# A change to a kernel

A Trainium2 kernel in raw Bass for eight cores. Each change is traced through the code before it is run; then its result is given, and at the end why.

## The inputs

From the reference program:

~~~python
kernel_name = 'mk_pixart_seq_d4_seqx_r4_17e43a'
~~~

The reference program's inputs, by name, type and shape, before any split over the cores:

~~~text
x: float32 [4, 512, 256]
cond_1024: float32 [4, 256]
ctx_1024: float32 [4, 64, 256]
L0_xcond_w_ada: float32 [256, 2304]
L0_xcond_b_ada: float32 [2304]
L0_xcond_w_qkv: float32 [256, 768]
L0_xcond_b_qkv: float32 [768]
L0_xcond_w_so: float32 [256, 256]
L0_xcond_b_so: float32 [256]
L0_xcond_w_q: float32 [256, 256]
L0_xcond_b_q: float32 [256]
L0_xcond_w_kv: float32 [256, 512]
L0_xcond_b_kv: float32 [512]
L0_xcond_w_co: float32 [256, 256]
L0_xcond_b_co: float32 [256]
L0_xcond_w_m1: float32 [256, 2048]
L0_xcond_b_m1: float32 [2048]
L0_xcond_w_m2: float32 [1024, 256]
L0_xcond_b_m2: float32 [256]
L1_xcond_Wq: float32 [256, 256]
L1_xcond_bq: float32 [256]
L1_xcond_Wkv: float32 [256, 512]
L1_xcond_bkv: float32 [512]
L1_xcond_Wp: float32 [256, 256]
L1_xcond_bp: float32 [256]
L1_xcond_Wss_q: float32 [256, 512]
L1_xcond_bss_q: float32 [512]
L1_xcond_Wss_kv: float32 [256, 512]
L1_xcond_bss_kv: float32 [512]
L2_xcond_W_mod: float32 [256, 1536]
L2_xcond_b_mod: float32 [1536]
L2_xcond_W_qkv: float32 [256, 768]
L2_xcond_b_qkv: float32 [768]
L2_xcond_W_proj: float32 [256, 256]
L2_xcond_b_proj: float32 [256]
L2_xcond_W_qc: float32 [256, 256]
L2_xcond_b_qc: float32 [256]
L2_xcond_W_kvc: float32 [256, 512]
L2_xcond_b_kvc: float32 [512]
L2_xcond_W_cproj: float32 [256, 256]
L2_xcond_b_cproj: float32 [256]
L2_xcond_W_mlp1: float32 [256, 1024]
L2_xcond_b_mlp1: float32 [1024]
L2_xcond_W_mlp2: float32 [1024, 256]
L2_xcond_b_mlp2: float32 [256]
L3_xcond_adaln_w: float32 [256, 1536]
L3_xcond_adaln_b: float32 [1536]
L3_xcond_qkv_w: float32 [256, 768]
L3_xcond_qkv_b: float32 [768]
L3_xcond_sa_proj_w: float32 [256, 256]
L3_xcond_sa_proj_b: float32 [256]
L3_xcond_q_w: float32 [256, 256]
L3_xcond_q_b: float32 [256]
L3_xcond_kv_w: float32 [256, 512]
L3_xcond_kv_b: float32 [512]
L3_xcond_ca_proj_w: float32 [256, 256]
L3_xcond_ca_proj_b: float32 [256]
L3_xcond_fc1_w: float32 [256, 1024]
L3_xcond_fc1_b: float32 [1024]
L3_xcond_fc2_w: float32 [1024, 256]
L3_xcond_fc2_b: float32 [256]
~~~

## The kernel

This version passes the check below. Parts that the changes do not touch are left out, as marked.

~~~python
from contextlib import ExitStack
import concourse.bass as bass
import concourse.mybir as mybir
F32 = mybir.dt.float32
F32R = mybir.dt.float32r
ALU = mybir.AluOpType
ACT = mybir.ActivationFunctionType
AX = mybir.AxisListType
P = 128
B, SEQ, C = 4, 512, 256
CORES = 8
HALVES = CORES // B
OWN = SEQ // HALVES
LC = 64
H, D = 16, 16
CH = C // P
LANES = 2
L = SEQ // LANES
TT = L // P
ST = SEQ // P
HC = H // CH
HID = 1024
MC = HID // P
SHIFT = 64
TOPK = 16
SCALE = D ** -0.5
PAD = 1024
BANK = PAD // 2
RP = 8
GROUPS, GH = 4, 4
RT = 4
RK = 4
PIECES = GH * L // BANK
HP = GH // PIECES
PICKED = GROUPS // CH
LOWEST = -3.4028234e38
MODS = [("L0_xcond_w_ada", "L0_xcond_b_ada", 9), ("L1_xcond_Wss_q", "L1_xcond_bss_q", 2),
        ("L1_xcond_Wss_kv", "L1_xcond_bss_kv", 2), ("L2_xcond_W_mod", "L2_xcond_b_mod", 6),
        ("L3_xcond_adaln_w", "L3_xcond_adaln_b", 6)]
NMOD = sum(n for _, _, n in MODS)
SOURCE = [(w, i) for w, _, n in MODS for i in range(n)]
SCALES = [1, 4, 7, 9, 11, 14, 17, 20, 23]
GATES = [2, 5, 8, 15, 18, 21, 24]
FIRST_MODS = 2
ROUND = 4
ROWS = P // ROUND
MOD_GROUPS = {"early": (FIRST_MODS, 9), "late": (9, NMOD)}
COLS = [("L0_xcond_b_qkv", 4), ("L0_xcond_b_q", 2), ("L0_xcond_b_kv", 2), ("L0_xcond_b_m1", 16),
# ... lines 49 to 51 left out
NCOL = sum(k for _, k in COLS)
SITES = [
# ... lines 54 to 76 left out
SELF, CROSS, MLP = ("win", "full"), ("topk", "cross"), ("swiglu", "gelu")
LOADS = {"win": 4, "full": 4, "topk": 5, "cross": 5, "swiglu": 3, "gelu": 3}
KEYS = {"win": P, "full": SEQ, "topk": LC, "cross": LC}
ONE_LANE = ("self3", "cross3", "mlp3")
def lanes(site):
    return range(1 if site["name"] in ONE_LANE else LANES)
BLOCKS_AT_ONCE = {"swiglu": 1, "gelu": 2}
DOWN = 4
def down_blocks(i):
    return range(i * MC // DOWN, (i + 1) * MC // DOWN)
def cuts(site):
    return TT if site["name"] in ONE_LANE and site["kind"] != "full" else 1
def rounds(group):
    lo, hi = MOD_GROUPS[group]
    return [range(v, min(v + ROUND, hi)) for v in range(lo, hi, ROUND)]
def segments(vecs):
    runs = []
    for v in vecs:
        w, i = SOURCE[v]
        if runs and runs[-1][0] == w:
            runs[-1][3] += 1
        else:
            runs.append([w, i, v, 1])
    return runs
def weight_pieces(site):
    up = CH * (2 * HID if site["kind"] == "swiglu" else HID)
    return [(a_, a_ + PAD) for lo, hi in ((0, up), (16 * C, 24 * C)) for a_ in range(lo, hi, PAD)]
def projected(si, lane):
    s = SITES[si]
    if s["kind"] in CROSS:
        return ("q",)
    return ("q", "k", "v") if lane in lanes(s) else ("k", "v")
def units_of_tile(si):
    return H * KEYS[SITES[si]["kind"]] // BANK
def core_units(site):
    return [(u, g) for u in lanes(site) for g in range(GROUPS)]
def last_core_values(si):
    full = [sj for sj in range(si) if SITES[sj]["kind"] == "full"][-1:]
    return [("core values", sj, u, GROUPS - 1, ST - 1) for sj in full for u in lanes(SITES[sj])]
def site_number(name):
    return [s["name"] for s in SITES].index(name)
def last_mlp(si):
    return [s["name"] for s in SITES[:si] if s["kind"] in MLP][-1]
def last_user_of_weights(site):
    same = [s for s in SITES[:site_number(site["name"])] if (s["kind"] in MLP) == (site["kind"] in MLP)]
    back = 1 if site["kind"] in MLP else 2
    return same[-back] if len(same) >= back else None
COSTS = {
# ... lines 125 to 128 left out
    "q": (("tensor", 1.75), ("scalar", 0.75)), "q full": (("tensor", 1.75), ("scalar", 0.75), ("vector", 0.85)),
    "k": (("tensor", 1.75), ("scalar", 0.75)), "k full": (("tensor", 1.75), ("scalar", 0.75), ("vector", 0.85)),
    "v": (("tensor", 1.75), ("vector", 0.65)),
    "blocks 0": (("vector", 2.2),), "blocks 1": (("scalar", 3.3),),
    "scores": (("tensor", 0.9), ("vector", 1.25)), "scores topk": (("tensor", 0.9), ("scalar", 0.5)),
    "select": (("vector", 1.15),), "shift": (("pool", 2.1),),
    "exp": (("scalar", 0.6),), "exp topk": (("scalar", 1.2), ("pool", 1.25)),
    "probs": (("tensor", 0.45), ("scalar", 0.5)), "values": (("tensor", 0.46),), "o4": (("scalar", 0.5),),
    "split": (("tensor", 0.45), ("vector", 0.55)), "output": (("tensor", 0.25), ("scalar", 0.28)),
    "out": (("tensor", 0.9), ("vector", 0.36)), "out gated": (("tensor", 0.9), ("vector", 0.75)),
    "down": (("tensor", 0.65),), "out mlp": (("tensor", 0.65), ("vector", 0.75)),
    "context stats": (("vector", 0.5), ("pool", 0.7)), "context norm": (("vector", 0.35),),
    "context turn": (("tensor", 0.25), ("scalar", 0.5)),
    "context keys": (("tensor", 0.65), ("scalar", 0.45), ("vector", 1.25)),
    "context values": (("tensor", 0.9), ("vector", 0.45)),
    "up swiglu": (("tensor", 1.35), ("scalar", 0.45), ("vector", 1.2)),
    "up gelu": (("tensor", 1.35), ("scalar", 0.9), ("vector", 1.3)),
# ... lines 146 to 160 left out
def cut(cost):
    return tuple((engine, round(0.5 * us + 0.1, 2)) for engine, us in cost)
HAND_OVER = 0.2
TABLES = {"exp": "exp", "exp topk": "exp", "core scores": "exp", "up swiglu": "silu", "up gelu": "gelu"}
TABLE_LOAD = 1.3
PAUSE, COLD = 2.0, 3.4
ARRIVAL = {"x0": 4, "x1": 6, "self0": 10, "early": 16, "context": 17, "cross0": 19, "mlp0": 27,
           "late0": 31, "late1": 34}
ENGINES = ("tensor", "scalar", "vector", "pool", "sync")
SLOTS = {"bank": 8, "pr": RP, "pT": RT, "o": 2, "rk": RK, "up": 2}
LANE_STAGES = ("stats", "norm", "bias", "turn in", "q", "k", "v", "store", "blocks", "scores", "select", "shift", "exp",
               "probs", "values", "o4", "split", "output", "up", "down", "out", "back", "gather")
UNIT_STAGES = ("scores", "select", "shift", "exp", "probs", "values")
AHEAD = {"self0": (85, 83), "cross0": (20, 0), "mlp0": (-20, -40), "cross1": (140, 80), "self2": (30, -100),
         "cross2": (-600, -80), "mlp2": (-90, 0), "self3": (-100, 0)}
AHEAD_BY_STAGE = {"mods": {"early": 60, "late": -900}, "context turn": {"cross1": -300, "cross3": -300},
# ... lines 177 to 179 left out
AHEAD_OF_ALL = {"stats": 40, "norm": 40, "turn in": 80, "q": -7, "k": 200, "v": -20, "scores": 30, "select": 100,
                "exp": 50, "probs": -22, "values": -40, "o4": -50, "output": -19, "down": -10, "out": -20,
                "gather": -4, "mods": 40}
class Schedule:
    def __init__(self):
        self.parts, self.needs, self.takes, self.leaves, self.table = {}, {}, {}, {}, {}
    def add(self, stage, cost, needs=(), takes=(), leaves=(), at_last=()):
        self.parts[stage] = COSTS[cost] if isinstance(cost, str) else cost
        self.table[stage] = TABLES.get(cost)
        for k in range(len(self.parts[stage])):
            self.needs[stage, k] = list(needs) if k == 0 else [(stage, k - 1)]
            if k == len(self.parts[stage]) - 1:
                self.needs[stage, k] += at_last
            self.takes[stage, k] = [(pool, who) for pool, who, part in takes if part == k]
            self.leaves[stage, k] = [(pool, who) for pool, who, part in leaves if part % len(self.parts[stage]) == k]
    def cost(self, stage, k):
        return self.parts[stage][k][1]
    def run(self):
        for part, needs in self.needs.items():
            self.needs[part] = list(dict.fromkeys(n if isinstance(n[0], tuple) else (n, len(self.parts[n]) - 1)
                                                  for n in needs))
        after = {part: [] for part in self.needs}
        for part, needs in self.needs.items():
            for n in needs:
                after[n].append(part)
        way, left = {}, {part: len(a_) for part, a_ in after.items()}
# ... lines 206 to 214 left out
        first = {}
        for part in way:
            what, si, *k = part[0]
            name = SITES[si]["name"]
            first[part] = way[part]
            if what in UNIT_STAGES:
                first[part] = way[("scores", si, *k[:3]), 0] - 0.01 * sum(k[1:3])
            first[part] += AHEAD_OF_ALL.get(what, 0)
            if what in LANE_STAGES:
                first[part] += AHEAD.get(name, (0, 0))[k[0]]
# ... lines 225 to 229 left out
        self.slot, self.before, self.order = {}, {}, {e: [] for e in ENGINES}
# ... lines 231 to 275 left out
def program_order():
    plan = Schedule()
    add = plan.add
    loaded = {"self0", "cross0", "mlp0"}
    for si, s in enumerate(SITES):
# ... lines 281 to 308 left out
    for si, s in enumerate(SITES):
        name, kind = s["name"], s["kind"]
# ... lines 311 to 319 left out
        before = [sj for sj in range(si) if SITES[sj]["kind"] in CROSS][-1:] if kind in CROSS else []
        if kind in CROSS:
# ... lines 322 to 334 left out
        if kind in MLP:
# ... lines 336 to 341 left out
        for u in range(LANES):
# ... lines 343 to 391 left out
            for t in range(TT):
                tile = (si, u, t)
                for part in range(per_tile):
                    unit = (si, u, t, part)
                    topk = " topk" if kind == "topk" else ""
                    keys = [("blocks", si, u, part * CH // per_tile)] if kind == "win" else [("context keys", si)]
                    add(("scores", *unit), "scores" + topk,
                        needs=[("q", si, u) if cuts(s) == 1 else ("q", si, u, t)] + keys,
                        takes=[("bank", ("scores", *unit), 0), ("pr", unit, 0)],
                        leaves=[("bank", ("scores", *unit), 1)])
                    ready = ("scores", *unit)
                    if topk:
                        for step in range(TOPK // 4):
# ... lines 405 to 415 left out
                        takes=[("bank", ("o", *tile), 0)], leaves=[("pT", unit, 0)])
# ... lines 417 to 481 left out
class Signal:
    def __init__(self, sem, known, step=1):
        self.sem, self.known, self.step = sem, known or {}, step
        self.order = {}
    def mark(self, event):
        assert event not in self.order, event
        self.order[event] = len(self.order) + 1
        return self.step
    def at(self, event):
        return self.step * self.known.get(event, 1)
    def all_of(self, events):
        return max(self.at(event) for event in events)
    def so_far(self):
        return self.step * len(self.order)
def build(nc, a, out, known):
    plan = program_order()
    order, before = plan.order, plan.before
    ctx = ExitStack()
    with ctx:
        starts = {}
        def sb(name, shape):
            starts[name] = nc.sbuf_base
            return ctx.enter_context(nc.sbuf_tensor(name, shape, F32))
        def over(name, like, shape, dt=F32, skip=0):
            return nc.alloc_sbuf_tensor_at(name, shape, dt, offset=starts[like] + skip)
# ... lines 507 to 511 left out
        qT = sb("qT", [P, LANES, CH, L])
        kT = sb("kT", [P, LANES, CH, L])
# ... lines 514 to 517 left out
        arena = sb("arena", [P, 2 * GROUPS * GH * SEQ])
        def in_arena(name, shape, dt, part, skip=0):
            return nc.alloc_sbuf_tensor_at(name, shape, dt, offset=start + part * half_bytes + skip)
        lane_bytes = half_bytes // LANES
        kd = [in_arena(f"kd{u}", [P, CH, HC, L], F32, 0, u * lane_bytes) for u in range(LANES)]
        hid = [in_arena(f"hid{u}", [P, MC, L], F32R, 0, u * lane_bytes) for u in range(LANES)]
        hid_low = [in_arena(f"hid_low{u}", [P, MC, L], F32R, 0, u * lane_bytes + lane_bytes // 2)
                   for u in range(LANES)]
# ... lines 526 to 533 left out
        gate_bias = {"early": in_arena("gate_bias_early", [P, 3, C], F32, 1, half_bytes // 4 + CH * 9 * C * 4),
                     "late": over("gate_bias_late", "q_parts", [P, 4, C])}
        rk = over("rk", "k_parts", [P, RK, BANK])
        kc = sb("kc", [P, CH, HC, LC])
        vp = sb("vp", [P, ST, H, 2 * D])
        pr = sb("pr", [P, RP, BANK])
        pT = sb("pT", [P, RT, BANK // P, P])
# ... lines 541 to 550 left out
        kTc = sb("kTc", [P, CH, LC])
        vc = sb("vc", [P, H // 2, 2, 2 * D])
        ident = sb("ident", [P, P])
        mask = sb("mask", [P, HC])
        brow = sb("brow", [P, P])
        bcol = sb("bcol", [P, P])
        mod_rows = sb("mod_rows", [P, 2, P])
        mod_bias = sb("mod_bias", [P, 2, P])
        modT = sb("modT", [P, NMOD * CH])
        stats = sb("stats", [P, 2, TT, 6])
# ... lines 561 to 569 left out
        pads = [ctx.enter_context(nc.psum_tensor(f"pad{i}", [P, PAD], F32)) for i in range(4)]
        nm_dram = nc.dram_tensor("maxima_rows", (2, 2, GH * L), F32, kind="Internal").ap()
        q_dram = nc.dram_tensor("stack_queries", (HC, D, 2, SEQ), F32, kind="Internal").ap()
        k_dram = nc.dram_tensor("stack_keys", (2, HC, D, 2, SEQ), F32, kind="Internal").ap()
        mod_dram = nc.dram_tensor("modulation_rows", (NMOD * C,), F32, kind="Internal").ap()
# ... lines 575 to 580 left out
        STACK = 4 * D
        MR = STACK + 2
        signals = {}
        def signal(name, step=1):
            sem = ctx.enter_context(nc.semaphore(name))
            signals[name] = Signal(sem, known.get(name), step)
            return signals[name]
# ... lines 588 to 633 left out
        def column(name, i):
            return bcol[:, col_of[name] + i:col_of[name] + i + 1]
        def modulation(vec, c):
            return modT[:, vec * CH + c:vec * CH + c + 1]
        def mod_event(vec):
            if vec < FIRST_MODS:
                return vector, ("modulation", "first")
            return pool, ("modulation", "early" if vec < MOD_GROUPS["early"][1] else "late")
        def cols(bank, n):
            first = bank % 2 * BANK
            return pads[bank // 2][:, first:first + n * C].rearrange("p (a b) -> p a b", a=n)
        def whole(bank):
            return pads[bank // 2][:, bank % 2 * BANK:(bank % 2 + 1) * BANK]
        bank_of = {who: i for (pool, who), i in plan.slot.items() if pool == "bank"}
# ... lines 648 to 652 left out
        def pr_read(who):
            if who[0] != "core scores":
                return "turned probs", who
            _, sj, u, g, e = who
            return "core values", sj, u, g, e // PIECES
# ... lines 658 to 661 left out
            def load_lane(u):
                sp.dma_start(x[:, u], a["x"][u * L:(u + 1) * L, :].rearrange("(t p) c -> p t c", p=P)) \
                    .then_inc(load_x[u].sem, load_x[u].mark("x"))
            def load_mods(dst, vecs, ld):
                for w, i, v, n in segments(vecs):
                    o = (v - vecs[0]) * C
                    sp.dma_start(dst[:, :, o:o + n * C],
                                 a[w][:, i * C:(i + n) * C].rearrange("(c p) n -> p c n", p=P)) \
                        .then_inc(ld.sem, ld.mark(v))
# ... lines 671 to 678 left out
                def w(dst, src):
                    sp.dma_start(dst, src).then_inc(ld.sem, ld.mark((s["name"], len(ld.order))))
                def row(dst, src):
                    w(dst, src.unsqueeze(0).broadcast_to([P, C]))
# ... lines 683 to 695 left out
            def load_mod_biases(group):
                lo, hi = MOD_GROUPS[group]
                if group == "late":
                    sp.wait_ge(tensor.sem, tensor.at(("mod rows", "late", (len(rounds("late")) - 1) // 2 * 2)))
                for i, v in enumerate(v for v in GATES if lo <= v < hi):
                    ld = load_mod_bias[group]
                    sp.dma_start(gate_bias[group][:, i, :], a["modulation_biases"][v * C:(v + 1) * C].unsqueeze(0)
                                 .broadcast_to([P, C])).then_inc(ld.sem, ld.mark(("gate", v)))
                sp.dma_start(mod_bias[0:(hi - lo) * CH, list(MOD_GROUPS).index(group), :],
                             a["modulation_biases"][lo * C:hi * C].rearrange("(k p) -> k p", p=P)) \
                    .then_inc(load_mod_bias[group].sem, load_mod_bias[group].mark("rows"))
            def load_made_mods(group):
                lo, hi = MOD_GROUPS[group]
                g = list(MOD_GROUPS).index(group)
                n = (hi - lo) * CH
                for r in range(len(rounds(group)))[-2:]:
                    sp.wait_ge(mod_out[r % 2].sem, mod_out[r % 2].at((group, r)))
                sp.dma_start(mod_rows[0:n, g, :], mod_dram[lo * C:hi * C].rearrange("(k p) -> k p", p=P)) \
                    .then_inc(load_mod_rows[group].sem, load_mod_rows[group].mark("rows"))
                for v in [v for v in GATES if lo <= v < hi]:
                    sp.dma_start(gates[:, GATES.index(v), :],
                                 mod_dram[v * C:(v + 1) * C].unsqueeze(0).broadcast_to([P, C])) \
                        .then_inc(load_gates[group].sem, load_gates[group].mark(v))
# ... lines 719 to 794 left out
        def _(gp):
            gp.memset(ident[:, :], 0.0).then_inc(pool.sem, pool.mark("ident 0"))
            gp.memset(mask[:, :], 1.0).then_inc(pool.sem, pool.mark("mask 1"))
            gp.memset(half[:, :], -0.5).then_inc(pool.sem, pool.mark("half"))
            gp.wait_ge(pool.sem, pool.at("half"))
# ... lines 800 to 802 left out
            gp.affine_select(out=mask[:, :], in_=mask[:, :], compare_op=ALU.is_ge, fill=0.0, base=0,
                             pattern=[[-D, HC]], channel_multiplier=1) \
                .then_inc(pool.sem, pool.mark("mask low"))
            gp.wait_ge(pool.sem, pool.at("mask low"))
            gp.affine_select(out=mask[:, :], in_=mask[:, :], compare_op=ALU.is_ge, fill=0.0, base=D - 1,
                             pattern=[[D, HC]], channel_multiplier=-1) \
                .then_inc(pool.sem, pool.mark("mask"))
            gp.wait_ge(pool.sem, pool.at("mask"))
            gp.memset(vp[:, :, :, D:2 * D], 1.0).then_inc(pool.sem, pool.mark("ones"))
            gp.memset(vc[:, :, :, :], 0.0).then_inc(pool.sem, pool.mark("vc 0"))
            gp.wait_ge(pool.sem, pool.at("vc 0"))
            for e in range(2):
                gp.memset(vc[e * LC:(e + 1) * LC, :, e, D:2 * D], 1.0) \
                    .then_inc(pool.sem, pool.mark("vc" if e else "vc half"))
                gp.wait_ge(pool.sem, pool.at("vc" if e else "vc half"))
            def bias(s, u):
                name = s["name"]
                row = place[name]["orow"]
                lw = load_w[SITES.index(s)]
                gp.wait_ge(lw.sem, lw.at((name, LOADS[s["kind"]] - 1)))
                gp.wait_ge(vector.sem, vector.all_of(("normed", name, u, t) for t in range(TT)))
                if s["gate"] is not None:
                    gp.tensor_tensor(gb[:, :], row, gates[:, GATES.index(s["gate"]), :], ALU.mult) \
                        .then_inc(pool.sem, pool.mark(("gated bias", name, u)))
                    gp.wait_ge(pool.sem, pool.at(("gated bias", name, u)))
                    row = gb[:, :]
                gp.tensor_tensor(x[:, u], x[:, u], row.unsqueeze(1).broadcast_to([P, TT, C]), ALU.add) \
                    .then_inc(pool.sem, pool.mark(("biased", name, u)))
                gp.wait_ge(pool.sem, pool.at(("biased", name, u)))
            for what, si, *k in order["pool"]:
                s = SITES[si]
                name, kind = s["name"], s["kind"]
                if what == "stats":
                    u, t = k
                    gp.wait_ge(vector.sem, vector.at(("stats", name, u, t)))
                    gp.tensor_scalar(rstd[:, u, t:t + 1], mv[:, u, t, 1:2], s["ln"][0], None, ALU.add) \
                        .then_inc(pool.sem, pool.mark(("var", name, u, t)))
# ... lines 840 to 842 left out
                if what == "context stats":
                    gp.wait_ge(vector.sem, vector.at(("ctx stats", name)))
                    gp.tensor_scalar(cstats[:, 8:9], cstats[:, 7:8], s["ctx_ln"][0], None, ALU.add) \
                        .then_inc(pool.sem, pool.mark(("ctx var", name)))
# ... lines 847 to 895 left out
                if what == "shift":
# ... lines 897 to 900 left out
                    gp.tensor_tensor(r3, r3, top[:, rk_slot[unit], 0, :, 0:1].broadcast_to([P, BANK // LC, LC]),
                                     ALU.subtract).then_inc(pool.sem, pool.mark(("rest shifted", unit)))
                    gp.tensor_tensor(p3, p3, top[:, rk_slot[unit], 0, :, 0:1].broadcast_to([P, BANK // LC, LC]),
                                     ALU.subtract).then_inc(pool.sem, pool.mark(("shifted", unit)))
                if what == "exp" and kind == "topk":
                    unit = (si, *k)
                    gp.wait_ge(scalar.sem, scalar.at(("exp", unit)))
                    gp.tensor_tensor(pr[:, pr_slot[unit], :], pr[:, pr_slot[unit], :], rk[:, rk_slot[unit], :],
                                     ALU.subtract).then_inc(pool.sem, pool.mark(("kept", unit)))
# ... lines 910 to 917 left out
        def _(act):
            act.wait_ge(vector.sem, vector.at("columns"))
# ... lines 920 to 922 left out
            def modulate(dst, src, vecs, c, event):
                if vecs[1] is None:
                    i = act.activation(dst, src, ACT.Copy)
                else:
                    i = act.activation(dst, src, ACT.Identity, bias=modulation(vecs[2], c),
                                       scale=modulation(vecs[1], c))
                i.then_inc(scalar.sem, scalar.mark(event))
            for what, si, *k in order["scalar"]:
# ... lines 931 to 959 left out
                                       bias=column(s.get("bq") or s["bqkv"], first + c)) \
                            .then_inc(scalar.sem, scalar.mark(event))
                if what == "blocks":
                    act.wait_ge(pool.sem, pool.at("mask"))
                    act.wait_ge(scalar.sem, scalar.at(("k", name, k[0], 0, CH - 1)))
                    for h in range(HC):
                        act.activation(kd[k[0]][:, 1, h, :], kT[:, k[0], 1, :], ACT.Copy, scale=mask[:, h:h + 1]) \
                            .then_inc(scalar.sem, scalar.mark(("blocks", name, k[0], 1, h)))
                if what == "context turn":
                    act.wait_ge(tensor.sem, tensor.at(("ctx turned", name)))
# ... lines 970 to 976 left out
                if what == "context keys":
                    act.wait_ge(tensor.sem, tensor.at(("ctx keys", name)))
                    for c in range(CH):
                        act.activation(kTc[:, c, :], whole(bank_of["context keys", si])[:, c * LC:(c + 1) * LC],
                                       ACT.Identity, bias=column(s["bkv"], c)) \
                            .then_inc(scalar.sem, scalar.mark(("ctx keys", name, c)))
                if what == "scores":
                    act.wait_ge(tensor.sem, tensor.at(("scores", unit)))
                    if before["pr", unit]:
                        act.wait_ge(tensor.sem, tensor.at(pr_read(before["pr", unit])))
                    act.activation(pr[:, pr_slot[unit], :], whole(bank_of["scores", *unit]), ACT.Copy) \
                        .then_inc(scalar.sem, scalar.mark(("copied", unit)))
                if what == "exp":
                    sig = pool if kind == "topk" else vector
                    act.wait_ge(sig.sem, sig.at(("shifted", unit)))
                    if kind == "topk":
                        act.activation(rk[:, rk_slot[unit], :], rk[:, rk_slot[unit], :], ACT.Exp, scale=SCALE) \
                            .then_inc(scalar.sem, scalar.mark(("rest exp", unit)))
                    act.activation(pr[:, pr_slot[unit], :], pr[:, pr_slot[unit], :], ACT.Exp, scale=SCALE) \
                        .then_inc(scalar.sem, scalar.mark(("exp", unit)))
                if what == "probs":
                    act.wait_ge(tensor.sem, tensor.at(("turned probs", unit)))
# ... lines 999 to 1012 left out
                if what == "output":
                    u, t = k
                    act.wait_ge(tensor.sem, tensor.at(("o turned", name, u, t)))
                    act.activation(oT[:, u, :, t * P:(t + 1) * P],
                                   whole(bank_of["o", si, u, t])[:, 0:C].rearrange("p (c q) -> p c q", c=CH),
                                   ACT.Copy).then_inc(scalar.sem, scalar.mark(("oT", name, u, t)))
                if what == "up":
                    u, m = k
# ... lines 1021 to 1067 left out
                        act.wait_ge(tensor.sem, tensor.at(pr_read(before["pr", who])))
# ... lines 1069 to 1084 left out
        def _(dve):
            def mine(event):
                dve.wait_ge(vector.sem, vector.at(event))
            dve.wait_ge(tensor.sem, tensor.at("columns"))
            dve.tensor_copy(bcol[:, 0:ncols], pads[1][:, 0:ncols]).then_inc(vector.sem, vector.mark("columns"))
# ... lines 1090 to 1102 left out
            def select(unit, step):
# ... lines 1104 to 1106 left out
                if step == 0:
                    dve.wait_ge(scalar.sem, scalar.at(("copied", unit)))
                    if before["rk", unit]:
                        dve.wait_ge(pool.sem, pool.at(("kept", before["rk", unit])))
# ... lines 1111 to 1125 left out
            for what, si, *k in order["vector"]:
# ... lines 1127 to 1130 left out
                if what == "stats":
# ... lines 1132 to 1134 left out
                    else:
                        mine(("x", SITES[si - 1]["name"], u, t))
                    dve.bn_stats(stats[:, u, t, :], x[:, u, t, :]).then_inc(vector.sem, vector.mark(("bn", name, u, t)))
                    mine(("bn", name, u, t))
                    dve.bn_aggr(mv[:, u, t, :], stats[:, u, t, :]) \
                        .then_inc(vector.sem, vector.mark(("stats", name, u, t)))
                if what == "norm":
                    u, t = k
                    dve.wait_ge(pool.sem, pool.at(("rstd", name, u, t)))
                    dve.tensor_scalar(hn[:, u, t, :], x[:, u, t, :], mv[:, u, t, 0:1], rstd[:, u, t:t + 1],
                                      ALU.subtract, ALU.mult).then_inc(vector.sem, vector.mark(("normed", name, u, t)))
                    if (si, u, t) == (0, 0, TT - 1):
                        dve.wait_ge(tensor.sem, tensor.at("first mods"))
                        dve.tensor_tensor(modT[:, 0:FIRST_MODS * CH], pads[2][:, 0:FIRST_MODS * CH],
                                          bcol[:, NCOL:NCOL + FIRST_MODS * CH], ALU.add) \
                            .then_inc(vector.sem, vector.mark("first mods"))
                        mine("first mods")
                        dve.tensor_scalar(modT[:, CH:2 * CH], modT[:, CH:2 * CH], 1.0, None, ALU.add) \
                            .then_inc(vector.sem, vector.mark(("modulation", "first")))
                if what == "turn in":
                    u, z = k
# ... lines 1156 to 1176 left out
                                      .broadcast_to([P, TT, H, D]), ALU.add) \
                        .then_inc(vector.sem, vector.mark(("v", name, u)))
                if what == "blocks":
                    dve.wait_ge(pool.sem, pool.at("mask"))
                    dve.wait_ge(scalar.sem, scalar.at(("k", name, k[0], 0, 0)))
                    for h in range(HC):
                        dve.tensor_scalar(kd[k[0]][:, 0, h, :], kT[:, k[0], 0, :], mask[:, h:h + 1], None, ALU.mult) \
                            .then_inc(vector.sem, vector.mark(("blocks", name, k[0], 0, h)))
                if what == "context stats":
                    dve.wait_ge(load_ctx.sem, load_ctx.at(1))
                    dve.bn_stats(cstats[:, 0:6], ctok[:, :]).then_inc(vector.sem, vector.mark(("ctx bn", name)))
                    mine(("ctx bn", name))
                    dve.bn_aggr(cstats[:, 6:8], cstats[:, 0:6]) \
                        .then_inc(vector.sem, vector.mark(("ctx stats", name)))
                if what == "context norm":
                    dve.wait_ge(pool.sem, pool.at(("ctx rstd", name)))
                    dve.tensor_scalar(cn[:, :], ctok[:, :], cstats[:, 6:7], cstats[:, 9:10], ALU.subtract,
                                      ALU.mult).then_inc(vector.sem, vector.mark(("ctx normed", name)))
                if what == "context keys":
                    dve.wait_ge(pool.sem, pool.at("mask"))
                    dve.wait_ge(scalar.sem, scalar.at(("ctx keys", name, CH - 1)))
                    for c in range(CH):
                        dve.tensor_tensor(kc[:, c], kTc[:, c, :].unsqueeze(1).broadcast_to([P, HC, LC]),
                                          mask[:, :].unsqueeze(2).broadcast_to([P, HC, LC]), ALU.mult) \
                            .then_inc(vector.sem, vector.mark(("ctx blocks", name, c)))
                if what == "context values":
                    dve.wait_ge(pool.sem, pool.at("vc"))
# ... lines 1204 to 1211 left out
                if what == "scores":
# ... lines 1213 to 1215 left out
                    scores_ = whole(bank_of["scores", *unit]).rearrange("p (h k) -> p h k", k=nk)
                    dve.wait_ge(tensor.sem, tensor.at(("scores", unit)))
                    dve.tensor_reduce(mx[:, slot, 0:nh], scores_, AX.X, ALU.max) \
                        .then_inc(vector.sem, vector.mark(("max", unit)))
                    if before["pr", unit]:
                        dve.wait_ge(tensor.sem, tensor.at(pr_read(before["pr", unit])))
                    mine(("max", unit))
                    dve.tensor_tensor(pr[:, slot, :].rearrange("p (h k) -> p h k", k=nk), scores_,
                                      mx[:, slot, 0:nh].unsqueeze(2).broadcast_to([P, nh, nk]), ALU.subtract) \
                        .then_inc(vector.sem, vector.mark(("shifted", unit)))
                if what == "select":
                    select(unit, k[3])
# ... lines 1228 to 1240 left out
                if what == "up":
# ... lines 1242 to 1246 left out
                    for j in range(BLOCKS_AT_ONCE[kind]):
                        src = act_out[:, slot + 2 * j, :]
                        dve.wait_ge(scalar.sem, scalar.at(("active", name, u, m + j)))
                        if kind == "swiglu":
# ... lines 1251 to 1253 left out
                            dve.scalar_tensor_tensor(out=dst, in0=cols(bank_of[what, si, u, m], 2)[:, 1, :],
                                                     scalar=column(s["b1"], MC + m), in1=src, op0=ALU.add,
                                                     op1=ALU.mult).then_inc(vector.sem,
                                                                            vector.mark(("product", name, u, m)))
                            mine(("product", name, u, m))
# ... lines 1259 to 1271 left out
                        dve.wait_ge(tensor.sem, tensor.at(("turn", name, *core_units(s)[n - 2])))
# ... lines 1273 to 1277 left out
                    dve.wait_ge(tensor.sem, tensor.at(("turn", name, u, g)))
# ... lines 1279 to 1301 left out
        def _(pe):
# ... lines 1303 to 1306 left out
                .then_inc(tensor.sem, tensor.mark("columns"))
# ... lines 1308 to 1317 left out
            def claim(banks_, drained_by):
                for held in dict.fromkeys(holder[b] for b in banks_):
                    if held:
                        pe.wait_ge(held[0].sem, held[0].at(held[1]))
                for b in banks_:
                    holder[b] = drained_by
            for what, si, *k in order["tensor"]:
# ... lines 1325 to 1377 left out
                if what == "context keys":
                    claim([bank_of[what, si]], (scalar, ("ctx keys", name, CH - 1)))
                    for m in range(CH):
                        for c in range(CH):
                            i = mm(b[:, m * LC:(m + 1) * LC], pl["kv"][:, c, m * P:(m + 1) * P], cT[:, c, 0, :],
                                   start=(c == 0), stop=(c == CH - 1))
                    i.then_inc(tensor.sem, tensor.mark(("ctx keys", name)))
                if what == "context values":
                    claim([bank_of[what, si]], (vector, ("ctx values", name, 1)))
                    for c in range(CH):
                        i = mm(b[:, 0:C], cT[:, c].rearrange("p e k -> p (e k)"),
                               pl["kv"][:, c, C:2 * C], start=(c == 0), stop=(c == CH - 1))
                    i.then_inc(tensor.sem, tensor.mark(("ctx values", name)))
                if what == "scores":
                    u, t, part = k
                    b, nk = bank_of["scores", *unit], KEYS[kind]
                    claim([b], (scalar, ("copied", unit)) if kind == "topk" else (vector, ("shifted", unit)))
                    pe.wait_ge(scalar.sem, scalar.at(("q", name, u, t * cuts(s) // TT, CH - 1)))
                    h = part * BANK // nk
                    c = h // HC
                    if kind == "win":
                        blocks = scalar if c else vector
                        pe.wait_ge(blocks.sem, blocks.at(("blocks", name, u, c, HC - 1)))
                        rhs = kd[u][:, c, h % HC:h % HC + BANK // nk, t * P:(t + 1) * P]
                        o = whole(b).rearrange("p (h k) -> p h k", k=nk)
                    else:
                        pe.wait_ge(vector.sem, vector.at(("ctx blocks", name, CH - 1)))
                        rhs, o = kc[:, c].rearrange("p h k -> p (h k)"), whole(b)
                    i = mm(o, qT[:, u, c, t * P:(t + 1) * P], rhs, start=True, stop=True)
                    i.then_inc(tensor.sem, tensor.mark(("scores", unit)))
                if what == "probs":
                    b = bank_of["probs", *unit]
                    claim([b], (scalar, ("pT", unit)))
# ... lines 1411 to 1416 left out
                if what == "values":
# ... lines 1418 to 1426 left out
                    pe.wait_ge(scalar.sem, scalar.at(("pT", unit)))
                    heads = P // KEYS[kind]
                    for j in range(BANK // P):
                        n = part * (BANK // P) + j
                        h = n * heads
                        v = vp[:, u * TT + t, h, :] if kind in SELF else vc[:, n].rearrange("p e d -> p (e d)")
                        r, g = h % GH * 2 * D, h // GH
# ... lines 1434 to 1562 left out
                        .then_inc(tensor.sem, tensor.mark(("turn", name, u, g)))
# ... lines 1564 to 1588 left out
def kernel(**inputs):
# ... lines 1590 to 1594 left out
    whole = {f"in_{k}": np.ascontiguousarray(v) for k, v in arrays.items() if k not in by_core}
    whole["in_modulation_biases"] = np.concatenate([arrays[b] for _, b, _ in MODS])
    blocks = [arrays[name][:k * P] for name, k in COLS] + [whole["in_modulation_biases"][:FIRST_MODS * C]]
    maps = []
    for core in range(CORES):
# ... lines 1600 to 1603 left out
        maps.append(dict(whole, in_x=own_first, in_column_rows=rows,
                         in_ctx=np.ascontiguousarray(arrays["ctx_1024"][b])))
    def program(known):
        nc = bacc.Bacc("TRN2", target_bir_lowering=False, num_devices=1)
        a = {k[3:]: nc.dram_tensor(k, v.shape, F32, kind="ExternalInput").ap() for k, v in maps[0].items()}
        out = nc.dram_tensor("out", (OWN, C), F32, kind="ExternalOutput").ap()
        return nc, build(nc, a, out, known)
# ... lines 1611 to 1616 left out
~~~

## The check

Each version is built for the chip and then run in the instruction-level simulator with its race detector on. The run must end, and the outputs must be finite and agree with the reference within bounds. A version can fail by a data race, a semaphore race, a deadlock, NaN or inf, wrong values, a read of memory that it has not written, or a refusal by the build. The simulator fills memory that was never written with NaN and refuses most reads of bytes that still belong to an earlier tile. The race detector takes semaphore waits and drains, with what follows from them, as order. Queue order serves between TensorE's matmuls and transposes, except in the row-tile case below; on another engine it does not order a compute instruction's write after an earlier compute instruction's read, whatever the distance. It also counts as data races, when nothing orders them, two engines on one PSUM bank and 32-partition quadrant, reads included; two matmuls from different row tiles of one tiling mode into one bank and quadrant; and two Pool instructions in which different Q7 cores both read or both write the same 16 partitions, the cores being counted from each operand's start partition. A wait on an engine's compute instruction covers its earlier compute instructions. Most reads of SBUF or PSUM bytes last written under another tensor's name are refused, padding included.

## Change 1, to the kernel above

~~~diff
--- before.py
+++ after.py
@@ -19,6 +19,8 @@
 TT = L // P
 ST = SEQ // P
 HC = H // CH
+RG = 2
+HR = HC // RG
 HID = 1024
 MC = HID // P
 SHIFT = 64
@@ -129,8 +131,8 @@
     "q": (("tensor", 1.75), ("scalar", 0.75)), "q full": (("tensor", 1.75), ("scalar", 0.75), ("vector", 0.85)),
     "k": (("tensor", 1.75), ("scalar", 0.75)), "k full": (("tensor", 1.75), ("scalar", 0.75), ("vector", 0.85)),
     "v": (("tensor", 1.75), ("vector", 0.65)),
-    "blocks 0": (("vector", 2.2),), "blocks 1": (("scalar", 3.3),),
-    "scores": (("tensor", 0.9), ("vector", 1.25)), "scores topk": (("tensor", 0.9), ("scalar", 0.5)),
+    "blocks 0": (("vector", 1.1),), "blocks 1": (("scalar", 1.65),),
+    "raw": (("tensor", 0.9),), "scores": (("vector", 1.25),), "scores topk": (("scalar", 0.5),),
     "select": (("vector", 1.15),), "shift": (("pool", 2.1),),
     "exp": (("scalar", 0.6),), "exp topk": (("scalar", 1.2), ("pool", 1.25)),
     "probs": (("tensor", 0.45), ("scalar", 0.5)), "values": (("tensor", 0.46),), "o4": (("scalar", 0.5),),
@@ -139,7 +141,7 @@
     "down": (("tensor", 0.65),), "out mlp": (("tensor", 0.65), ("vector", 0.75)),
     "context stats": (("vector", 0.5), ("pool", 0.7)), "context norm": (("vector", 0.35),),
     "context turn": (("tensor", 0.25), ("scalar", 0.5)),
-    "context keys": (("tensor", 0.65), ("scalar", 0.45), ("vector", 1.25)),
+    "context keys": (("tensor", 0.65), ("scalar", 0.45), ("vector", 0.65)),
     "context values": (("tensor", 0.9), ("vector", 0.45)),
     "up swiglu": (("tensor", 1.35), ("scalar", 0.45), ("vector", 1.2)),
     "up gelu": (("tensor", 1.35), ("scalar", 0.9), ("vector", 1.3)),
@@ -168,7 +170,7 @@
            "late0": 31, "late1": 34}
 ENGINES = ("tensor", "scalar", "vector", "pool", "sync")
 SLOTS = {"bank": 8, "pr": RP, "pT": RT, "o": 2, "rk": RK, "up": 2}
-LANE_STAGES = ("stats", "norm", "bias", "turn in", "q", "k", "v", "store", "blocks", "scores", "select", "shift", "exp",
+LANE_STAGES = ("stats", "norm", "bias", "turn in", "q", "k", "v", "store", "blocks", "raw", "scores", "select", "shift", "exp",
                "probs", "values", "o4", "split", "output", "up", "down", "out", "back", "gather")
 UNIT_STAGES = ("scores", "select", "shift", "exp", "probs", "values")
 AHEAD = {"self0": (85, 83), "cross0": (20, 0), "mlp0": (-20, -40), "cross1": (140, 80), "self2": (30, -100),
@@ -218,7 +220,7 @@
             name = SITES[si]["name"]
             first[part] = way[part]
             if what in UNIT_STAGES:
-                first[part] = way[("scores", si, *k[:3]), 0] - 0.01 * sum(k[1:3])
+                first[part] = way[("raw", si, *k[:2], k[2] // RG), 0] - 0.01 * sum(k[1:3])
             first[part] += AHEAD_OF_ALL.get(what, 0)
             if what in LANE_STAGES:
                 first[part] += AHEAD.get(name, (0, 0))[k[0]]
@@ -394,11 +396,14 @@
                 for part in range(per_tile):
                     unit = (si, u, t, part)
                     topk = " topk" if kind == "topk" else ""
-                    keys = [("blocks", si, u, part * CH // per_tile)] if kind == "win" else [("context keys", si)]
-                    add(("scores", *unit), "scores" + topk,
-                        needs=[("q", si, u) if cuts(s) == 1 else ("q", si, u, t)] + keys,
-                        takes=[("bank", ("scores", *unit), 0), ("pr", unit, 0)],
-                        leaves=[("bank", ("scores", *unit), 1)])
+                    if part % RG == 0:
+                        pair = [(si, u, t, part + r) for r in range(RG)]
+                        keys = [("blocks", si, u, part // RG)] if kind == "win" else [("context keys", si)]
+                        add(("raw", si, u, t, part // RG), "raw",
+                            needs=[("q", si, u) if cuts(s) == 1 else ("q", si, u, t)] + keys,
+                            takes=[("bank", ("scores", *p_), 0) for p_ in pair])
+                    add(("scores", *unit), "scores" + topk, needs=[("raw", si, u, t, part // RG)],
+                        takes=[("pr", unit, 0)], leaves=[("bank", ("scores", *unit), 0)])
                     ready = ("scores", *unit)
                     if topk:
                         for step in range(TOPK // 4):
@@ -519,7 +524,7 @@
         def in_arena(name, shape, dt, part, skip=0):
             return nc.alloc_sbuf_tensor_at(name, shape, dt, offset=start + part * half_bytes + skip)
         lane_bytes = half_bytes // LANES
-        kd = [in_arena(f"kd{u}", [P, CH, HC, L], F32, 0, u * lane_bytes) for u in range(LANES)]
+        kd = [in_arena(f"kd{u}", [P, CH, HR, L], F32, 0, u * lane_bytes) for u in range(LANES)]
         hid = [in_arena(f"hid{u}", [P, MC, L], F32R, 0, u * lane_bytes) for u in range(LANES)]
         hid_low = [in_arena(f"hid_low{u}", [P, MC, L], F32R, 0, u * lane_bytes + lane_bytes // 2)
                    for u in range(LANES)]
@@ -534,7 +539,7 @@
         gate_bias = {"early": in_arena("gate_bias_early", [P, 3, C], F32, 1, half_bytes // 4 + CH * 9 * C * 4),
                      "late": over("gate_bias_late", "q_parts", [P, 4, C])}
         rk = over("rk", "k_parts", [P, RK, BANK])
-        kc = sb("kc", [P, CH, HC, LC])
+        kc = sb("kc", [P, CH, HR, LC])
         vp = sb("vp", [P, ST, H, 2 * D])
         pr = sb("pr", [P, RP, BANK])
         pT = sb("pT", [P, RT, BANK // P, P])
@@ -552,6 +557,7 @@
         vc = sb("vc", [P, H // 2, 2, 2 * D])
         ident = sb("ident", [P, P])
         mask = sb("mask", [P, HC])
+        row_mask = sb("row_mask", [P, HR])
         brow = sb("brow", [P, P])
         bcol = sb("bcol", [P, P])
         mod_rows = sb("mod_rows", [P, 2, P])
@@ -808,6 +814,8 @@
                              pattern=[[D, HC]], channel_multiplier=-1) \
                 .then_inc(pool.sem, pool.mark("mask"))
             gp.wait_ge(pool.sem, pool.at("mask"))
+            gp.tensor_tensor(row_mask[:, :], mask[:, 0:HR], mask[:, HR:HC], ALU.add) \
+                .then_inc(pool.sem, pool.mark("row mask"))
             gp.memset(vp[:, :, :, D:2 * D], 1.0).then_inc(pool.sem, pool.mark("ones"))
             gp.memset(vc[:, :, :, :], 0.0).then_inc(pool.sem, pool.mark("vc 0"))
             gp.wait_ge(pool.sem, pool.at("vc 0"))
@@ -960,10 +968,11 @@
                                        bias=column(s.get("bq") or s["bqkv"], first + c)) \
                             .then_inc(scalar.sem, scalar.mark(event))
                 if what == "blocks":
-                    act.wait_ge(pool.sem, pool.at("mask"))
+                    act.wait_ge(pool.sem, pool.at("row mask"))
                     act.wait_ge(scalar.sem, scalar.at(("k", name, k[0], 0, CH - 1)))
-                    for h in range(HC):
-                        act.activation(kd[k[0]][:, 1, h, :], kT[:, k[0], 1, :], ACT.Copy, scale=mask[:, h:h + 1]) \
+                    for h in range(HR):
+                        act.activation(kd[k[0]][:, 1, h, :], kT[:, k[0], 1, :], ACT.Copy,
+                                       scale=row_mask[:, h:h + 1]) \
                             .then_inc(scalar.sem, scalar.mark(("blocks", name, k[0], 1, h)))
                 if what == "context turn":
                     act.wait_ge(tensor.sem, tensor.at(("ctx turned", name)))
@@ -1177,10 +1186,11 @@
                                       .broadcast_to([P, TT, H, D]), ALU.add) \
                         .then_inc(vector.sem, vector.mark(("v", name, u)))
                 if what == "blocks":
-                    dve.wait_ge(pool.sem, pool.at("mask"))
+                    dve.wait_ge(pool.sem, pool.at("row mask"))
                     dve.wait_ge(scalar.sem, scalar.at(("k", name, k[0], 0, 0)))
-                    for h in range(HC):
-                        dve.tensor_scalar(kd[k[0]][:, 0, h, :], kT[:, k[0], 0, :], mask[:, h:h + 1], None, ALU.mult) \
+                    for h in range(HR):
+                        dve.tensor_scalar(kd[k[0]][:, 0, h, :], kT[:, k[0], 0, :], row_mask[:, h:h + 1], None,
+                                          ALU.mult) \
                             .then_inc(vector.sem, vector.mark(("blocks", name, k[0], 0, h)))
                 if what == "context stats":
                     dve.wait_ge(load_ctx.sem, load_ctx.at(1))
@@ -1193,11 +1203,11 @@
                     dve.tensor_scalar(cn[:, :], ctok[:, :], cstats[:, 6:7], cstats[:, 9:10], ALU.subtract,
                                       ALU.mult).then_inc(vector.sem, vector.mark(("ctx normed", name)))
                 if what == "context keys":
-                    dve.wait_ge(pool.sem, pool.at("mask"))
+                    dve.wait_ge(pool.sem, pool.at("row mask"))
                     dve.wait_ge(scalar.sem, scalar.at(("ctx keys", name, CH - 1)))
                     for c in range(CH):
-                        dve.tensor_tensor(kc[:, c], kTc[:, c, :].unsqueeze(1).broadcast_to([P, HC, LC]),
-                                          mask[:, :].unsqueeze(2).broadcast_to([P, HC, LC]), ALU.mult) \
+                        dve.tensor_tensor(kc[:, c], kTc[:, c, :].unsqueeze(1).broadcast_to([P, HR, LC]),
+                                          row_mask[:, :].unsqueeze(2).broadcast_to([P, HR, LC]), ALU.mult) \
                             .then_inc(vector.sem, vector.mark(("ctx blocks", name, c)))
                 if what == "context values":
                     dve.wait_ge(pool.sem, pool.at("vc"))
@@ -1388,23 +1398,32 @@
                         i = mm(b[:, 0:C], cT[:, c].rearrange("p e k -> p (e k)"),
                                pl["kv"][:, c, C:2 * C], start=(c == 0), stop=(c == CH - 1))
                     i.then_inc(tensor.sem, tensor.mark(("ctx values", name)))
-                if what == "scores":
-                    u, t, part = k
-                    b, nk = bank_of["scores", *unit], KEYS[kind]
-                    claim([b], (scalar, ("copied", unit)) if kind == "topk" else (vector, ("shifted", unit)))
+                if what == "raw":
+                    u, t, n = k
+                    pair = [(si, u, t, RG * n + r) for r in range(RG)]
+                    ts = slice(t * P, (t + 1) * P)
+                    for p_ in pair:
+                        claim([bank_of["scores", *p_]],
+                              (scalar, ("copied", p_)) if kind == "topk" else (vector, ("shifted", p_)))
                     pe.wait_ge(scalar.sem, scalar.at(("q", name, u, t * cuts(s) // TT, CH - 1)))
-                    h = part * BANK // nk
-                    c = h // HC
                     if kind == "win":
-                        blocks = scalar if c else vector
-                        pe.wait_ge(blocks.sem, blocks.at(("blocks", name, u, c, HC - 1)))
-                        rhs = kd[u][:, c, h % HC:h % HC + BANK // nk, t * P:(t + 1) * P]
-                        o = whole(b).rearrange("p (h k) -> p h k", k=nk)
+                        blocks = scalar if n else vector
+                        pe.wait_ge(blocks.sem, blocks.at(("blocks", name, u, n, HR - 1)))
+                        for r, p_ in enumerate(pair):
+                            rs_ = slice(r * P // RG, (r + 1) * P // RG)
+                            mm(whole(bank_of["scores", *p_]).rearrange("p (h k) -> p h k", k=P),
+                               qT[rs_, u, n, ts], kd[u][rs_, n, :, ts], start=True, stop=True) \
+                                .then_inc(tensor.sem, tensor.mark(("scores", p_)))
                     else:
                         pe.wait_ge(vector.sem, vector.at(("ctx blocks", name, CH - 1)))
-                        rhs, o = kc[:, c].rearrange("p h k -> p (h k)"), whole(b)
-                    i = mm(o, qT[:, u, c, t * P:(t + 1) * P], rhs, start=True, stop=True)
-                    i.then_inc(tensor.sem, tensor.mark(("scores", unit)))
+                        for c in range(CH):
+                            for r, p_ in enumerate(pair):
+                                rs_ = slice(r * P // RG, (r + 1) * P // RG)
+                                i = mm(whole(bank_of["scores", *p_])[:, c * HR * LC:(c + 1) * HR * LC],
+                                       qT[rs_, u, c, ts], kc[rs_, c].rearrange("p h k -> p (h k)"),
+                                       start=True, stop=True)
+                                if c == CH - 1:
+                                    i.then_inc(tensor.sem, tensor.mark(("scores", p_)))
                 if what == "probs":
                     b = bank_of["probs", *unit]
                     claim([b], (scalar, ("pT", unit)))
@@ -1427,7 +1446,7 @@
                     pe.wait_ge(scalar.sem, scalar.at(("pT", unit)))
                     heads = P // KEYS[kind]
                     for j in range(BANK // P):
-                        n = part * (BANK // P) + j
+                        n = part * (BANK // P) + j if kind in SELF else j // RG * (HC // 2) + part * RG + j % RG
                         h = n * heads
                         v = vp[:, u * TT + t, h, :] if kind in SELF else vc[:, n].rearrange("p e d -> p (e d)")
                         r, g = h % GH * 2 * D, h // GH
~~~

### Trace

1. The hunks, in order.
   - Constants: `RG = 2`, `HR = 4`.
   - `COSTS`: "blocks", "context keys" shortened. "scores" loses its tensor part to a new "raw".
   - `LANE_STAGES` gains "raw"; `first` for unit stages starts from `way[("raw", ...), 0]`.
   - `program_order`: one "raw" per pair of units takes two banks; "scores" takes `pr` and leaves its bank.
   - `kd` and `kc` have HR slots instead of HC. New `row_mask` [P, 4].
   - Pool adds two halves of `mask` into `row_mask`, event "row mask".
   - ScalarE and VectorE "blocks" and "context keys" wait for "row mask" and loop or broadcast over HR.
   - TensorE: "scores" becomes "raw", with 64-row operands and two banks.
   - "values": index `n` is permuted for cross sites.

2. Keys and counts. `units_of_tile` gives 16*128/512 = 4 for win and 16*64/512 = 2 for topk and cross. Both are even, so `part % RG == 0` starts every pair: win has raw n = 0, 1; cross has n = 0. The key `part // RG` gives 0, 0, 1, 1 for win, the same as the former `part * CH // per_tile`. In `first`, `k[2] // RG` names the same raws, and select's extra index `k[3]` is outside `k[:2], k[2]`. Keys agree.

3. Does `row_mask` hold what the matmul needs? The two affine_selects keep mask[p, h] = 1 where p // 16 == h. The sum of columns 0..3 and 4..7 gives row_mask[p, h] = 1 where p // 16 % 4 == h. Rows 0..63 select heads 0..3 of a chunk and rows 64..127 select heads 4..7. The add follows `gp.wait_ge(pool.sem, pool.at("mask"))`, so its inputs have landed. All operands start at partition 0 in SBUF, legal for Pool. Readers on ScalarE and VectorE wait for "row mask". The next Pool memset writes `vp`, disjoint bytes. Closed.

4. Win scores by hand. n = 0, r = 0: rows 0..63 of `qT[rs_, u, 0, ts]` against `kd[u][0:64, 0, :, ts]`, shape [64, 4, 128], into one whole bank of 512 fp32. Block h holds q·k over rows 16h..16h+15, head h: unit 0 is heads 0..3. r = 1: rows 64..127 give heads 4..7, unit 1. n = 1, r = 1: heads 12..15, unit 3. The former code put heads `part*4..part*4+3` in unit `part`, so SELF keeps its value index. The contraction includes rows of the other three heads, but masked keys are zero there. Values agree.

5. Cross scores. Unit r receives c = 0 in columns 0..255 and c = 1 in 256..511, holding heads c*8 + r*4 + h. Probability block j covers columns 128j, that is c = j // 2 and heads 8c + 4r + 2(j % 2) and the next. The new `n` is `j // 2 * 4 + part * 2 + j % 2`: part 0 gives 0, 1, 4, 5; part 1 gives 2, 3, 6, 7. With `h = n * heads`, these are heads 0, 2, 8, 10 and 4, 6, 12, 14, exactly the blocks. `r` and `g` follow from h, so each output goes to its own place. The last n is still 7. Max, select and shift work per 64-key head, independent of which head it is.

6. Does the second `start=True` into a bank destroy the first? In cross, c = 0 and c = 1 of one unit use one bank with disjoint columns. The Trainium skill's PSUM page states that a first-flag clears bits, not data, and neither output accumulates later. Columns 0..255 survive.

7. Row tiles. r = 0 and r = 1 run in different row tiles and may overlap. The same PSUM page forbids different row tiles of one tiling mode in one bank and quadrant. The pair's banks are two simultaneous holdings, hence distinct slots, and within one bank r is constant. A later raw may put r = 1 in a bank that formerly held r = 0: `claim([bank_of["scores", *p_]], ...)` waits for the reader ("shifted" or "copied"), which itself waited for `tensor.at(("scores", p_))`. A semaphore chain separates them.

8. Can a reader start early? Win increments on its only matmul per unit. Cross increments only at c == CH - 1, after c = 0 of the same row tile; the Trainium skill's TensorE page says matmuls complete in program order. VectorE reading unit 0's bank while unit 1's matmul runs touches another bank. Every ("scores", unit) event is marked once. Closed.

9. Operands. `qT` and `kd` slices both start at partition 0 or 64 with 64 rows, which matches a legal row position; output spans 128 partitions of one bank, 2 KiB. `kd[rs_, n, :, ts]` stays inside the tensor. `tensor` waits for the block event `HR - 1` on the engine that wrote chunk n: VectorE for 0, ScalarE for 1. All four slots are written by then, and the q wait covers both chunks through `CH - 1`.

10. Overwrites. `kd` shrinks inside its arena place, so it touches a subset of earlier bytes. `kc` at a later cross site is rewritten by VectorE after it consumed earlier scores: directly through `tensor.at(("scores", unit))`, or for topk through select's wait on "copied", whose copy waited for the matmul. The last such wait covers earlier TensorE reads. `row_mask` adds 16 bytes while `kc` frees 2 KiB, so space falls.

11. `pr` is now taken by the reading engine rather than by TensorE. Both readers keep `if before["pr", unit]` with a wait on `pr_read` before writing. Banks: "raw" takes two of the eight, each left by its own "scores". Does taking two at once invite a deadlock? The allocation loop of run is left out; the printed parts show only that the order is drawn from a simulation with releases, and "scores" need only "raw" and a `pr` slot. No cycle shows in the printed parts. How the allocator handles two takes from one pool in one part cannot be seen.

12. Weighing: head mapping, mask, waits and PSUM use all close. The riskiest new access is the pair of concurrent 64-row matmuls, closed by the two distinct banks and `claim([bank_of["scores", *p_]], ...)`. The remaining doubt lies in the unseen allocator and the unseen output lines of "values". The forecast is a pass.

Verdict before the run: it passes the check (chance of passing: 84 in 100).

### Result

The version passed the check.

## Why change 1 passed

A near version failed with a data race:

~~~text
PsumBankConflict: PSUM bank conflict (core 0): PE WRITE(pad2) and the earlier PE WRITE(pad2) both use PSUM bank 5, partitions 0-31, and nothing orders them: the earlier instruction is PE instruction #277 and engine PE is only synchronized with PE instructions through #272. PSUM collision: two Tensor Engine matmuls from different row tiles (stationary operands at SBUF partitions 0 and 64, tiling mode 64x128) write the same PSUM bank quadrant (partitions 0-127 and 0-127) without ordering. The PE array runs different row tiles of one tiling mode concurrently; on trn2 this is NRT error 1004 (PSUM_COLLISION) at 4 or more fp32 columns per matmul and silently wrong sums at 1-2 columns.
[cut]
~~~

From that version to this one:

~~~diff
--- before.py
+++ after.py
@@ -1417,12 +1417,11 @@
                     else:
                         pe.wait_ge(vector.sem, vector.at(("ctx blocks", name, CH - 1)))
-                        for step in range(RG):
-                            for c, p_ in enumerate(pair):
-                                r = (c + step) % RG
+                        for c in range(CH):
+                            for r, p_ in enumerate(pair):
                                 rs_ = slice(r * P // RG, (r + 1) * P // RG)
-                                i = mm(whole(bank_of["scores", *p_])[:, r * HR * LC:(r + 1) * HR * LC],
+                                i = mm(whole(bank_of["scores", *p_])[:, c * HR * LC:(c + 1) * HR * LC],
                                        qT[rs_, u, c, ts], kc[rs_, c].rearrange("p h k -> p (h k)"),
                                        start=True, stop=True)
-                                if step == RG - 1:
+                                if c == CH - 1:
                                     i.then_inc(tensor.sem, tensor.mark(("scores", p_)))
                 if what == "probs":
@@ -1448,5 +1447,5 @@
                     heads = P // KEYS[kind]
                     for j in range(BANK // P):
-                        n = part * (BANK // P) + j
+                        n = part * (BANK // P) + j if kind in SELF else j // RG * (HC // 2) + part * RG + j % RG
                         h = n * heads
                         v = vp[:, u * TT + t, h, :] if kind in SELF else vc[:, n].rearrange("p e d -> p (e d)")
~~~

The easiest place to break was the cross branch of "raw". Each unit's bank gets two matmuls there, and matmuls on partitions 0-63 and 64-127 run in different row tiles. The rule, given by the message and by the Trainium skill's PSUM page, is that different row tiles of one tiling mode may not write one bank and quadrant without ordering.

This version writes `for c in range(CH): for r, p_ in enumerate(pair):`. The row half `r` is tied to the unit `p_`, so both matmuls into one bank use the same 64 rows, and the column slice follows `c`. The other row tile writes the pair's other bank.

The near version tied `c` to the unit and took `r = (c + step) % RG`. Unit 0's bank got rows 0-63 at step 0 and rows 64-127 at step 1, with no semaphore wait between the two. That fits the message: stationary operands at partitions 0 and 64, one bank, no order. The unit belongs to a site of kind topk or cross: the win branch is the same in both versions, and a win unit has one matmul per bank.

Tying `r` to the unit changes which heads a bank holds: for part 0, heads 0-3 and 8-11. The new `n` in "values" gives 0, 1, 4, 5 there, which picks those heads. Across pairs, `claim([bank_of["scores", *p_]], ...)` puts a reader's semaphore between the row tiles.

The trace in hindsight. The forecast was right. Step 7 decided it: "within one bank r is constant" is the property the near version lacked, and `claim` covers later users of the bank. Step 5's recount of the heads holds: 0, 2, 8, 10 and 4, 6, 12, 14 as first heads of the blocks. 

Step 11 rested on the omitted allocation lines of `run`; the pass settles in the simulator that taking two banks in one part neither deadlocks nor gives one bank twice. Step 12's doubt about the omitted output lines of "values" is settled there too, since the outputs agreed. No chip run is shown.

To carry over. When a matmul is split into row tiles on TensorE, list for each PSUM bank and quadrant the start partitions of the operands of every matmul of one tiling mode that writes it between two semaphore waits or drains that cover the earlier matmuls; they must be one row tile. If that regroups heads between banks, recompute the index of every later reader.
